# A change to a kernel

A Trainium2 kernel in raw Bass. Each change is traced through the code before it is run; then its result is given, and at the end why.

## The inputs

From the reference program:

~~~python
kernel_name = 'mk_metaformer_d4_conv_nchw256_r4_7f69bf'
~~~

The reference program's inputs, by name, type and shape:

~~~text
x: float32 [16, 64, 16, 16]
L0_conv_memory: float32 [1, 64, 1, 16]
L0_conv_W_qkv: float32 [384, 64]
L0_conv_W_out: float32 [64, 128]
L0_conv_b_out: float32 [64]
L0_conv_ln_g: float32 [64]
L0_conv_ln_b: float32 [64]
L0_ffn_router_w: float32 [8, 64]
L0_ffn_w1: float32 [8, 682, 64]
L0_ffn_w2: float32 [8, 64, 682]
L0_ffn_w3: float32 [8, 682, 64]
L1_conv_q1_w: float32 [32, 32]
L1_conv_q1_b: float32 [32]
L1_conv_q2_w: float32 [32, 32]
L1_conv_q2_b: float32 [32]
L1_conv_k1_w: float32 [32, 32]
L1_conv_k1_b: float32 [32]
L1_conv_k2_w: float32 [32, 32]
L1_conv_k2_b: float32 [32]
L1_conv_v1_w: float32 [32, 32]
L1_conv_v1_b: float32 [32]
L1_conv_v2_w: float32 [32, 32]
L1_conv_v2_b: float32 [32]
L1_conv_proj1_w: float32 [32, 32]
L1_conv_proj1_b: float32 [32]
L1_conv_proj2_w: float32 [32, 32]
L1_conv_proj2_b: float32 [32]
L1_conv_logit_scale: float32 [8, 1, 1]
L1_conv_mlp_w1: float32 [32, 2]
L1_conv_mlp_b1: float32 [32]
L1_conv_mlp_w2: float32 [8, 32]
L1_ffn_gate_w: float32 [64, 8]
L1_ffn_gate_b: float32 [8]
L1_ffn_W1: float32 [8, 64, 128]
L1_ffn_b1: float32 [8, 128]
L1_ffn_W2: float32 [8, 128, 64]
L1_ffn_b2: float32 [8, 64]
L2_conv_W: float32 [64, 64]
L2_conv_bias: float32 [64]
L2_ffn_Wg: float32 [64, 8]
L2_ffn_bg: float32 [8]
L2_ffn_W1: float32 [8, 64, 256]
L2_ffn_b1: float32 [8, 256]
L2_ffn_W2: float32 [8, 256, 64]
L2_ffn_b2: float32 [8, 64]
L3_conv_W: float32 [64, 64, 3, 3]
L3_ffn_router_w: float32 [8, 64]
L3_ffn_w1: float32 [8, 64, 64]
L3_ffn_b1: float32 [8, 64]
L3_ffn_w2: float32 [8, 64, 64]
L3_ffn_b2: float32 [8, 64]
~~~

## The kernel

This version passes the check below. Parts that the changes do not touch are left out, as marked.

~~~python
from contextlib import ExitStack
import numpy as np
import concourse.bass as bass
from concourse import mybir
F32 = mybir.dt.float32
F16 = mybir.dt.float16
BF16 = mybir.dt.bfloat16
ALU = mybir.AluOpType
ACT = mybir.ActivationFunctionType
AX = mybir.AxisListType
P = 128
C = 64
KC = C + 1
B = 16
SIDE = 16
N = SIDE * SIDE
T = B * N
NT = T // P
TPG = 4
GROUPS = NT // TPG
# ... lines 21 to 46 left out
        self.sem, self.eng, self.base, self.k, self.i, self.per, self.start = sem, None, 0, 0, None, 0, 0
# ... lines 48 to 63 left out
def metaformer(nc, x, ident, wt_rank, selector_d, sort_d, rows_d, slots_d, L0, F0, L1, F1, L2, F2, L3, F3, out):
    ctx = ExitStack()
    with ctx:
        def sb(name, shape, dt=F32):
            return ctx.enter_context(nc.sbuf_tensor(name + "_sb", shape, dt))
        def sem(name):
            return ctx.enter_context(nc.semaphore(name))
        ps = ctx.enter_context(nc.psum_tensor("ps", [P, 8, BANK], F32))
# ... lines 72 to 74 left out
        idn = sb("idn", [P, P])
# ... lines 76 to 101 left out
        rel_bias = sb("rel_bias", [P, 2, HEADS1, N])
# ... lines 103 to 114 left out
        b_ps, b_act, b_dram = (sem(f"bias_{n}") for n in ("ps", "act", "dram"))
# ... lines 116 to 153 left out
        def norm_stage(eps, stacked=False, prepare=None, beside=None):
# ... lines 155 to 160 left out
            def wide(v, s):
                return v.unsqueeze(2).broadcast_to((P, s.stop - s.start, C))
            with nc.Block() as block:
                if n0 == 0:
                    @block.sync
                    def _(sp):
# ... lines 167 to 169 left out
                        load(sp, "const", idn[:, :], ident)
# ... lines 171 to 177 left out
                        load(sp, "f", ln_rows[:, :, :], L0[4].unsqueeze(0).broadcast_to((P, 3, C)))
# ... lines 179 to 225 left out
                def _(act):
# ... lines 227 to 243 left out
                    if stacked:
                        for k in range(GROUPS):
                            act.wait_ge(s_turned, GROUPS * n0 + k + 1)
                            nc.scalar.activation(x16[0:C, k * GTOK:(k + 1) * GTOK], ps[0:C, k, :], ACT.Copy,
                                                 scale=TOKEN_SCALE).then_inc(s_high, 1)
                        if n0 == 0:
                            nc.scalar.copy(idn_bf[:, :], idn[:, :])
                            nc.scalar.copy(idn16[:, :], idn[:, :])
# ... lines 252 to 272 left out
                def _(pe):
# ... lines 274 to 285 left out
                    for k in range(GROUPS):
                        if k % (GROUPS // 2) == 0:
                            pe.wait_ge(s_scaled, 2 * n0 + k // (GROUPS // 2) + 1)
                        for t in range(TPG):
                            last = nc.tensor.transpose(ps[0:C, k, t * P:(t + 1) * P],
                                                       xn_tok[:, k * TPG + t, :], idn[:, :])
# ... lines 292 to 300 left out
        class GroupNorm:
# ... lines 302 to 309 left out
            def wide(self, row, g):
                return st[:, row, self.tiles(g)].unsqueeze(2).broadcast_to((P, TPG, C))
# ... lines 312 to 349 left out
            def turn(self, pe, g):
# ... lines 351 to 354 left out
                for t in range(TPG):
                    last = nc.tensor.transpose(ps[0:C, self.bank, t * P:(t + 1) * P], xn_group[:, t, :], idn[:, :])
# ... lines 357 to 359 left out
            def copy(self, act, g):
                act.wait_ge(g_turned, g + (self.n0 + 1))
                if self.stacked:
                    nc.scalar.activation(x16[0:C, self.columns(g)], ps[0:C, self.bank, :], ACT.Copy,
# ... lines 364 to 370 left out
        class GroupNormInPlace(GroupNorm):
# ... lines 372 to 394 left out
            def turn(self, pe, g):
# ... lines 396 to 399 left out
                for t in range(TPG):
                    last = nc.tensor.transpose(self.turned(g)[:, t * P:(t + 1) * P], xn_tok[:, g * TPG + t, :], idn[:, :])
                last.then_inc(g_turned, 1)
            def copy(self, act, g):
                act.wait_ge(g_turned, g + (self.n0 + 1))
                nc.scalar.activation(x16[0:C, self.columns(g)], self.turned(g), ACT.Copy,
# ... lines 406 to 411 left out
        class SortNorm:
            def __init__(self, n0):
                self.base = 2 * n0
            def wide(self, row, q):
                return st[:, row, quarters[q]].unsqueeze(2).broadcast_to((P, NT // 4, C))
# ... lines 417 to 439 left out
        def linear_attention():
# ... lines 441 to 449 left out
            k_exp = sbl("k_exp", [HID0, 2, N + MEM])
# ... lines 451 to 476 left out
            with nc.Block() as block:
                @block.scalar
                def _(act):
                    c = act_chain.on(act)
                    act.wait_ge(loaded["f"], want["f"])
                    nc.scalar.activation(qvk16[:, 0, :], qvk_w[:, :], ACT.Copy, scale=WEIGHT_SCALE).then_inc(l0_setup, 1)
# ... lines 483 to 488 left out
                    def exps(g):
                        act.wait_ge(k_max, g + 1)
                        for b in range(2):
                            nc.scalar.activation(k_exp[:, b, 0:N], kp[:, b, :], ACT.Exp, scale=UNSCALE,
                                                 bias=nk_max[:, b, 1:2], accum_out=k_sum[:, b, 0:1])
                            last = nc.scalar.activation(k_exp[:, b, N:], k_mem[:, :], ACT.Exp,
# ... lines 495 to 499 left out
                    def take_values(g):
                        act.wait_ge(values_ps, g + 1)
                        nc.scalar.activation(v_tok[:, :, :], v_ps, ACT.Copy, scale=UNSCALE).then_inc(v_copied, 1)
# ... lines 503 to 528 left out
                def _(pe):
# ... lines 530 to 548 left out
                    def turn_keys(g):
                        pe.wait_ge(k_exped, g + 1)
                        for b in range(2):
                            for j in range(2):
                                nc.tensor.transpose(ps[:, 3, (2 * b + j) * P:(2 * b + j + 1) * P],
                                                    k_exp[:, b, j * P:(j + 1) * P], idn[:, :])
                            last = nc.tensor.transpose(ps[0:MEM, 4, b * P:(b + 1) * P],
                                                       k_exp[:, b, N:], idn[:, :])
                        last.then_inc(kt_ps, 1)
                    def turn_queries(g):
                        pe.wait_ge(q_ready, g + 1)
                        for t in range(TPG):
                            last = nc.tensor.transpose(ps[:, 7, t * P:(t + 1) * P],
                                                       q_tok[:, t, :, :].rearrange("p h d -> p (h d)"), idn[:, :])
# ... lines 563 to 610 left out
                def _(pool):
                    c = pool_chain.on(pool)
                    pool.wait_ge(loaded["f"], want["f"])
                    def rows(r):
                        return ln_rows[:, r, :].unsqueeze(1).broadcast_to((P, TPG, C))
                    def finish(g):
# ... lines 617 to 628 left out
                        nc.gpsimd.tensor_tensor(y_fin[:, :, :], y_tok[:, 0, :, :],
                                                y_st[:, 3, :].unsqueeze(2).broadcast_to((P, TPG, C)),
# ... lines 631 to 638 left out
                def _(dve):
# ... lines 640 to 646 left out
                    def wide4(v, n=C):
                        return v.unsqueeze(2).broadcast_to((P, TPG, n))
                    def rows(r):
                        return ln_rows[:, r, :].unsqueeze(1).broadcast_to((P, TPG, C))
# ... lines 651 to 663 left out
                    def maxima(g):
# ... lines 665 to 673 left out
                        nc.vector.tensor_tensor(q_tok[:, :, :, :], q_ps,
                                                q_st[:, 0, :, :].unsqueeze(3).broadcast_to((P, TPG, HEADS0, DH0)),
# ... lines 676 to 679 left out
                    def query_ready(g):
                        c.link(nc.vector.reciprocal(q_st[:, 1, :, :], q_st[:, 0, :, :]))
                        nc.vector.tensor_tensor(q_tok[:, :, :, :], q_tok[:, :, :, :],
                                                q_st[:, 1, :, :].unsqueeze(3).broadcast_to((P, TPG, HEADS0, DH0)),
# ... lines 684 to 688 left out
                    def masked(g):
                        dve.wait_ge(ctx_ps, g + 1)
                        nc.vector.tensor_tensor(ctx_t[:, :, :],
                                                ps[:, 5, 0:2 * P].rearrange("p (b d) -> p b d", b=2),
                                                head_mask[:, :].unsqueeze(1).broadcast_to((P, 2, HID0)),
# ... lines 694 to 754 left out
        def split_weights(chunks, engines, only=None):
# ... lines 756 to 766 left out
            if act is not None:
                for n, (src, col) in enumerate(chunks):
# ... lines 769 to 773 left out
                    nc.scalar.activation(w16[:, 0, col:col + width], w_stage[:, m % 4 * STAGE:m % 4 * STAGE + width],
                                         ACT.Copy, scale=WEIGHT_SCALE).then_inc(w_high, 1)
# ... lines 776 to 794 left out
        def route(dve, c, bank, gating):
# ... lines 796 to 798 left out
            mx, r1, total, top, inv, inv2 = (rs[:, n, :] for n in range(6))
            def wide(v):
                return v.unsqueeze(2).broadcast_to((P, NT, E))
            ranks = rank[:, :].unsqueeze(1).broadcast_to((P, NT, E))
            c.link(nc.vector.tensor_scalar(logits, ps[:, bank, 0:NT * E].rearrange(
                "p (t e) -> p t e", e=E), UNSCALE, None, ALU.mult))
            c.link(nc.vector.tensor_tensor(logits, logits, router_b[:, :].unsqueeze(1).broadcast_to((P, NT, E)),
# ... lines 806 to 822 left out
            if gating == "two":
                c.link(nc.vector.reciprocal(inv, top))
            else:
                c.link(nc.vector.reciprocal(inv, total))
            if gating == "floor":
                c.link(nc.vector.tensor_tensor(top, top, inv, ALU.mult))
                c.link(nc.vector.tensor_scalar(top, top, 1e-12, None, ALU.max))
                c.link(nc.vector.reciprocal(inv2, top))
                c.link(nc.vector.tensor_tensor(inv, inv, inv2, ALU.mult))
            c.link(nc.vector.tensor_tensor(hot1, hot1, wide(inv), ALU.mult))
# ... lines 833 to 837 left out
        def half_wide(v):
            return v.unsqueeze(2).broadcast_to((P, NT // 2, E))
        half_ranks = rank[:, :].unsqueeze(1).broadcast_to((P, NT // 2, E))
# ... lines 841 to 850 left out
        def half_logits(dve, c, h, bank):
# ... lines 852 to 854 left out
            c.link(nc.vector.scalar_tensor_tensor(logits, at_ps, UNSCALE,
                                                  router_b[:, :].unsqueeze(1).broadcast_to((P, NT // 2, E)),
# ... lines 857 to 876 left out
        def half_floor(c, h):
            (_, _, hot1, _, _, _), (_, _, total, top, inv, inv2) = half_tables(h)
            c.link(nc.vector.reciprocal(inv, total))
            c.link(nc.vector.tensor_tensor(top, top, inv, ALU.mult))
            c.link(nc.vector.tensor_scalar(top, top, 1e-12, None, ALU.max))
            c.link(nc.vector.reciprocal(inv2, top))
            c.link(nc.vector.tensor_tensor(inv, inv, inv2, ALU.mult))
            c.link(nc.vector.tensor_tensor(hot1, hot1, half_wide(inv), ALU.mult))
# ... lines 885 to 903 left out
        def late_experts(tiles_per_expert, func, gating, F, norm):
# ... lines 905 to 956 left out
            with nc.Block() as block:
# ... lines 958 to 963 left out
                def _(pe):
# ... lines 965 to 993 left out
                    def turn(p, pair, g):
                        pe.wait_ge(y_copied, pair + y0)
                        for t in range(TPG):
                            last = nc.tensor.transpose(ps[:, y_bank(p, pair), t * P:(t + 1) * P],
                                                       y_sb[:, p % 2, t * P:(t + 1) * P], idn[:, :])
# ... lines 999 to 1039 left out
                def _(dve):
                    c = dve_chain.on(dve)
                    route(dve, c, LOGITS, gating)
                    def add(p, pair, g):
                        tiles = bass.ds(g * TPG, TPG)
                        dve.wait_ge(yt_ps, pair + t0)
                        nc.vector.tensor_tensor(
                            gated[:, :, :, :], ps[:, y_bank(p, pair), :].rearrange("p (t a c) -> p t a c", t=TPG, a=2),
                            gates[:, tiles, 2 * p:2 * p + 2].unsqueeze(3).broadcast_to((P, TPG, 2, C)),
# ... lines 1049 to 1067 left out
        def experts(tiles, func, F):
# ... lines 1069 to 1112 left out
            with nc.Block() as block:
                @block.tensor
                def _(pe):
# ... lines 1116 to 1158 left out
                    def step(i, k):
# ... lines 1160 to 1164 left out
                        if (g := group_of(k, i, Y_TURN)) is not None:
# ... lines 1166 to 1168 left out
                            for t in range(TPG):
                                last = nc.tensor.transpose(ps[:, YT, t * P:(t + 1) * P],
                                                           y_sb[:, t * P:(t + 1) * P], idn[:, :])
# ... lines 1172 to 1244 left out
        def cast_small(act, dve, biases):
            n = at["cast"]
            if act is not None:
                act.wait_ge(loaded["f"], want["f"])
                nc.scalar.activation(router16[:, 0, :], router_w[:, :], ACT.Copy, scale=WEIGHT_SCALE).then_inc(s_cast, 1)
# ... lines 1250 to 1274 left out
        def routed_experts():
# ... lines 1276 to 1287 left out
            def split_high(act, n):
                act.wait_ge(w_loaded[n % 2], 32 * (n // 2 + 1))
                nc.scalar.activation(w16[:, 0, n * CHUNK0:(n + 1) * CHUNK0],
                                     w_stage[:, n % 2 * CHUNK0:(n % 2 + 1) * CHUNK0], ACT.Copy,
# ... lines 1292 to 1362 left out
            with nc.Block() as block:
# ... lines 1364 to 1381 left out
                def _(act):
# ... lines 1383 to 1391 left out
                    nc.scalar.copy(iota16[:, :, :], iota.unsqueeze(2).broadcast_to((P, P, 2)))
                    nc.scalar.activation(turn16[:, :], iota[:, 0:TOPK * NT], ACT.Copy, bias=1.0).then_inc(s_prepared, 1)
# ... lines 1394 to 1403 left out
                    for n in range(LIST_CHUNKS):
                        act.wait_ge(s_hot, n + 1)
                        nc.scalar.activation(coded[:, n % 2, :, 0, :, :], hot_col[:, n % 2, :, :, :], ACT.Copy,
# ... lines 1407 to 1439 left out
                    for h, s in enumerate(halves):
                        act.wait_ge(y_loaded[h], 32)
                        for t in range(s.start, s.stop):
                            last = nc.scalar.activation(sq[:, t, :], sq[:, t, :], ACT.Copy, scale=gates[:, 1, t:t + 1])
# ... lines 1444 to 1480 left out
                def _(dve):
                    c = dve_chain.on(dve)
                    def wide(v, n):
                        return v.unsqueeze(2).broadcast_to((P, NT // 2, n))
                    def wide_all(v):
                        return v.unsqueeze(2).broadcast_to((P, NT, E))
# ... lines 1487 to 1507 left out
                    mx, r1, total, top, inv, inv2 = (rs[:, n, :] for n in range(6))
                    ranks = rank[:, :].unsqueeze(1).broadcast_to((P, NT, E))
# ... lines 1510 to 1535 left out
                    c.link(nc.vector.tensor_tensor(more[:, :, :],
                                                   ps[:, PREFIX, E:2 * E].unsqueeze(2).broadcast_to((P, E, NT // 2)),
                                                   steps.unsqueeze(1).broadcast_to((P, E, NT // 2)), ALU.is_gt))
                    c.link(nc.vector.tensor_reduce(own, more[:, :, :], AX.X, ALU.add))
                    c.link(nc.vector.tensor_tensor(earlier[:, :, :], lower, own.unsqueeze(1).broadcast_to((P, E, E)), ALU.mult))
# ... lines 1541 to 1543 left out
                    c.link(nc.vector.tensor_tensor(rest, ranked, base.unsqueeze(1).broadcast_to((P, NT, E)), ALU.add))
# ... lines 1545 to 1557 left out
                    def of_chunk(v, n, rows):
                        return v[:, n * PER_CHUNK:(n + 1) * PER_CHUNK].rearrange(
                            "p (m n) -> p m n", n=2).unsqueeze(2).broadcast_to((P, PAIRS, rows, 2))
                    def every_pair(rows):
                        return iota16[:, 0:rows, :].unsqueeze(1).broadcast_to((P, PAIRS, rows, 2))
# ... lines 1563 to 1582 left out
                    c.link(nc.vector.tensor_tensor(ends[:, :, :], iota[0:1, 0:NB].unsqueeze(2).broadcast_to((1, NB, E - 1)),
                                                   last_[0:1, 0:E - 1].unsqueeze(1).broadcast_to((1, NB, E - 1)), ALU.is_ge))
# ... lines 1585 to 1593 left out
                    c.link(nc.vector.reciprocal(inv, total))
                    c.link(nc.vector.tensor_tensor(top, top, inv, ALU.mult))
                    c.link(nc.vector.tensor_scalar(top, top, 1e-9, None, ALU.add))
                    c.link(nc.vector.reciprocal(inv2, top))
                    c.link(nc.vector.tensor_tensor(inv, inv, inv2, ALU.mult))
                    c.link(nc.vector.tensor_tensor(gates[:, :, :], gates[:, :, :],
                                                   inv.unsqueeze(1).broadcast_to((P, TOPK, NT)), ALU.mult))
# ... lines 1601 to 1768 left out
        def attention():
# ... lines 1770 to 1798 left out
            o_ch = w2[0:KC, 5 * GTOK:5 * GTOK + N]
# ... lines 1800 to 1805 left out
            class Beside:
                def sync(self, sp):
                    load(sp, "l1", qkv_w[:, :], L1["qkv_w"])
                    load(sp, "l1", proj_w[:, :], L1["proj_w"])
                    load(sp, "l1", scale[:, :], L1["scale"].unsqueeze(0).broadcast_to((P, 2 * HEADS1)))
                    load_small(sp, F1)
                def vector(self, dve):
# ... lines 1813 to 1815 left out
                    for n in range(3):
                        w = qkv_w[0:C, n * C:(n + 1) * C]
                        nc.vector.tensor_tensor(w, w, idn[0:C, 0:C], ALU.add)
# ... lines 1819 to 1842 left out
            with nc.Block() as block:
# ... lines 1844 to 1918 left out
                def _(dve):
# ... lines 1920 to 1929 left out
                    def invert(p):
# ... lines 1931 to 1937 left out
                        c.link(nc.vector.tensor_tensor(
                            y, y, scale[:, :].unsqueeze(1).broadcast_to((P, 2 * TPG, 2 * HEADS1)), ALU.mult))
                    def split_parts(g):
                        low, part = lows[:, g % 2, :, :], parts[g % 2]
                        tiles = slice(g * TPG, (g + 1) * TPG)
                        c.link(nc.vector.tensor_tensor(
                            low.rearrange("p t (h d) -> p t h d", d=DH1),
                            qk[:, tiles, :].rearrange("p t (h d) -> p t h d", d=DH1),
                            norm[:, 1, tiles, :].unsqueeze(3).broadcast_to((P, TPG, 2 * HEADS1, DH1)), ALU.mult))
# ... lines 1947 to 1976 left out
            pick = idn[:, :].rearrange("p (s v) -> p s v", v=VPAD)[:, :, 0:VW]
            def o_view(q):
                return ps[:, 6 + q, 0:2 * HEADS1 * VW].rearrange("p (h v) -> p h v", v=VW)
            def o_turned(q):
                return ps[0:C, 6 + q, N:2 * N]
# ... lines 1982 to 2010 left out
            with nc.Block() as block:
# ... lines 2012 to 2020 left out
                def _(pe):
                    def scores(k, i):
# ... lines 2023 to 2027 left out
                        for a in range(2):
                            for u in range(2):
                                r = 32 * (unit[1] % 4 + u)
                                last = nc.tensor.matmul(
                                    ps[:, (k + u) % SB, a * N:(a + 1) * N],
# ... lines 2033 to 2037 left out
                    def step(i, k):
# ... lines 2039 to 2046 left out
                        if (unit := units(k, i, 0)) is not None:
                            pe.wait_ge(exped, unit[0] + 2)
                            for u in range(2):
                                for a in range(2):
                                    for m in range(2):
                                        last = nc.tensor.transpose(ps[:, 4 + u, (2 * a + m) * P:(2 * a + m + 1) * P],
                                                                   prob[(k + u) % RING][:, a, m * P:(m + 1) * P], idn[:, :])
# ... lines 2054 to 2080 left out
                        if (b := image(k, i, O_TURN)) is not None:
# ... lines 2082 to 2084 left out
                            for j in range(2):
                                last = nc.tensor.transpose(o_turned(q)[:, j * P:(j + 1) * P],
                                                           o_tok[:, j, :, :].rearrange("p h d -> p (h d)"), idn[:, :])
# ... lines 2088 to 2117 left out
                            nc.scalar.activation(tok_sq[:, (k - O_SQUARE) // UPI % 2, :, :],
                                                 centred[:, bass.ds(b * 2, 2), :], ACT.Square).then_inc(s_squared, 1)
                    stream(act, step, first=2)
                @block.gpsimd
                def _(pool):
                    c = pool_chain.on(pool)
                    for b in range(B):
                        tiles = slice(2 * b, 2 * b + 2)
                        pool.wait_ge(s_var, norm0 + b + 1)
                        c.link(nc.gpsimd.tensor_tensor(st[:, 3, tiles], st[:, 2, tiles],
                                                       neg_half[:, :].broadcast_to((P, 2)), ALU.pow))
                        c.link(nc.gpsimd.tensor_tensor(scaled, centred[:, tiles, :],
                                                       st[:, 3, tiles].unsqueeze(2).broadcast_to((P, 2, C)), ALU.mult))
                        c.link(nc.gpsimd.tensor_copy(xs_halves[:, tiles, 0:C], scaled))
                        c.link(nc.gpsimd.tensor_tensor(xs_halves[:, tiles, C:2 * C], scaled, xs_halves[:, tiles, 0:C],
                                                       ALU.subtract))
                @block.vector
                def _(dve):
                    c = dve_chain.on(dve)
                    def step(i, k):
                        if (unit := units(k, i, 0)) is not None:
                            nt, hp = unit[1] // 4, unit[1] % 4
                            if units(k, i, -RING) is not None:
                                dve.wait_ge(pt_ps, unit[0] + (1 - RING))
                            dve.wait_ge(s_ps, unit[0] + 1)
                            dve.sem_inc(scores_seen, 1)
                            for a in range(2):
                                last = nc.vector.tensor_tensor_reduce(
                                    out=prob[k % RING][:, a, :], in0=ps[:, k % SB, a * N:(a + 1) * N],
                                    in1=rel_bias[:, nt, hp + 4 * a, :], scale=1.0, scalar=3e38,
                                    op0=ALU.add, op1=ALU.min, accum_out=nmax[:, k % RING, a:a + 1])
                            last.then_inc(shifted, 1)
                        if (unit := units(k, i, -5)) is not None and k % 2:
                            dve.wait_ge(pt_ps, unit[0] + 1)
                            nc.vector.tensor_copy(prob_t[:, (k - 5) % 4, :], ps[:, 4, :]).then_inc(pt_dve, 1)
                        if (b := image(k, i, O_HEADS)) is not None:
                            dve.wait_ge(o_ps, b + 1)
                            nc.vector.tensor_copy(o_heads[:, :], ps[:, 6 + (k - O_HEADS) // UPI % 2, :]
                                                  ).then_inc(heads_copied, 1)
                        if (b := image(k, i, O_NORM)) is not None:
                            view = o_view((k - O_NORM) // UPI % 2)
                            dve.wait_ge(view_ps, b + 1)
                            nc.vector.reciprocal(inv_sum[:, :], view[:, :, DH1]).then_inc(sums_inverted, 1)
                            dve.wait_ge(sums_inverted, b + 1)
                            nc.vector.tensor_tensor(o_tok[:, :, :, :].rearrange("p t h d -> p (t h) d"), view[:, :, 0:DH1],
                                                    inv_sum[:, :].unsqueeze(2).broadcast_to((P, 2 * HEADS1, DH1)),
                                                    ALU.mult).then_inc(o_ready, 1)
                        if (b := image(k, i, O_ADD)) is not None:
                            dve.wait_ge(out_ps, b + 1)
                            xb = x_tok[:, bass.ds(b * 2, 2), :]
                            nc.vector.tensor_tensor(xb, xb, o_out((k - O_ADD) // UPI % 2), ALU.add).then_inc(out_added, 1)
                        if (b := image(k, i, O_CENTRE)) is not None:
                            tiles = bass.ds(b * 2, 2)
                            dve.wait_ge(out_added, b + 1)
                            nc.vector.tensor_reduce(st[:, 0, tiles], x_tok[:, tiles, :], AX.X, ALU.add,
                                                    negate=True).then_inc(tokens_summed, 1)
                            dve.wait_ge(tokens_summed, b * 2 + 1)
                            nc.vector.scalar_tensor_tensor(
                                centred[:, tiles, :], st[:, 0, tiles].unsqueeze(2).broadcast_to((P, 2, C)), 1.0 / C,
                                x_tok[:, tiles, :], ALU.mult, ALU.add).then_inc(s_centred, 1)
                        if (b := image(k, i, O_VARIANCE)) is not None:
                            tiles = bass.ds(b * 2, 2)
                            dve.wait_ge(s_squared, b + (norm0 + 1))
                            nc.vector.tensor_reduce(st[:, 1, tiles], tok_sq[:, (k - O_VARIANCE) // UPI % 2, :, :],
                                                    AX.X, ALU.add).then_inc(tokens_summed, 1)
                            dve.wait_ge(tokens_summed, b * 2 + 2)
                            nc.vector.tensor_scalar(st[:, 2, tiles], st[:, 1, tiles], TOKEN_SCALE ** -2 / C,
                                                    1e-5 * TOKEN_SCALE ** -2, ALU.mult, ALU.add).then_inc(s_var, 1)
                    stream(dve, step, first=2)
        image_o_ps, image_o_copied, image_ot_ps, image_added = (
            sem(f"image_{n}") for n in ("o_ps", "o_copied", "ot_ps", "added"))
        images = dict(convolution=GROUPS, added=0)
        def similarity():
            map_w = sbl("map_w", [KC, C])
            x_two = sbl("x2_two", [P, 2, GTOK])
            ones = sbl("x2_ones", [P, P])
            inv_sq = sbl("inv_sq", [P, NT])
            diag = sbl("inv_sq_diag", [P, 2, TPG, P])
            tx = sbl("tx", [P, 2, TPG, C])
            dots = sbl("dots", [P, TPG, N])
# ... lines 2198 to 2205 stand in the diff
            norm = GroupNormInPlace(1e-5, [5] * 5 + [0, 1, 2])
            STEPS = GROUPS + 4
            CHUNKS = len(chunks_of(F2))
            PREPARE = (7, 9)
            with nc.Block() as block:
                @block.sync
                def _(sp):
                    load(sp, "maps", map_w[:, :], L2)
                    load_small(sp, F2)
                    prepare_experts(F2, sp=sp)
                @block.gpsimd
                def _(pool):
# ... lines 2218 to 2245 stand in the diff
                            act.wait_ge(relu_square, 2 * g)
                        nc.scalar.activation(dots[:, :, :], ps[:, g % 2 * 2:g % 2 * 2 + 2, :].rearrange(
                            "p b (t n) -> p (b t) n", n=N), ACT.Relu).then_inc(relu_square, 1)
                        if g >= 2:
                            act.wait_ge(o_ps, g - 1)
                        act.wait_ge(relu_square, 2 * g + 1)
                        nc.scalar.activation(dots_sq[:, g % 2, :, :], dots[:, :, :], ACT.Square).then_inc(relu_square, 1)
                    def mapped(g):
# ... lines 2254 to 2262 stand in the diff
                            act.wait_ge(o_ps, s)
# ... lines 2264 to 2277 stand in the diff
                                    split_weights(chunks_of(F2), (None, act, None), only=n)
                        if s == PREPARE[-1]:
                            cast_small(act, None, False)
                @block.tensor
                def _(pe):
                    def products(g):
                        cols = slice(g * GTOK, (g + 1) * GTOK)
                        x_one = xn_ch[0:C, cols]
                        pe.wait_ge(x_doubled, g + 1)
                        if g >= 2:
                            pe.wait_ge(relu_square, 2 * (g - 2) + 1)
                        for j in range(2):
                            nc.tensor.matmul(ps[:, g % 2 * 2, j * N:(j + 1) * N], x_one[:, j * P:(j + 1) * P],
                                             x_one[:, 0:N], start=True, stop=True)
                            last = nc.tensor.matmul(ps[:, g % 2 * 2 + 1, j * N:(j + 1) * N],
                                                    x_two[C:P, g % 2, N + j * P:N + (j + 1) * P],
                                                    x_two[C:P, g % 2, N:2 * N], start=True, stop=True)
                        last.then_inc(dot_ps, 1)
                    def inverse(g):
                        pe.wait_ge(diag_ready, g + 1)
                        if g == 0:
# ... lines 2299 to 2304 stand in the diff
                        if g >= 1:
                            pe.wait_ge(tx_copied, g)
                        for t in range(TPG):
                            last = nc.tensor.matmul(ps[:, 6, t * C:(t + 1) * C],
                                                    xn_ch[:, g * GTOK + t * P:g * GTOK + (t + 1) * P],
                                                    map_w[:, :], start=True, stop=True)
                        last.then_inc(tx_ps, 1)
                    def turn(g):
                        pe.wait_ge(o_copied, g + 1)
                        if g >= 1:
                            pe.wait_ge(added_o, g)
                        for j in range(2):
                            last = nc.tensor.transpose(ps[:, 7, N + j * P:N + (j + 1) * P],
                                                       o_ch[:, j * P:(j + 1) * P], idn[:, :])
                        last.then_inc(ot_ps, 1)
                    def out(g):
                        pe.wait_ge(tx_copied, g + 1)
                        pe.wait_ge(sim, g + 1)
                        pe.sem_inc(pe_passed, 1)
                        for j in range(2):
                            for b in range(2):
                                last = nc.tensor.matmul(ps[b * C:(b + 1) * C, 7, 0:N], tx[:, g % 2, 2 * b + j, :],
                                                        dots_sq[:, g % 2, 2 * b + j, :], start=(j == 0), stop=(j == 1),
                                                        skip_group_check=True)
                        last.then_inc(o_ps, 1)
                    products(0)
                    inverse(0)
                    pe.wait_ge(loaded["maps"], want["maps"])
                    mapped(0)
                    products(1)
                    for s in range(STEPS):
                        if 0 <= s - 1 < GROUPS:
                            turn(s - 1)
                        if s + 1 < GROUPS:
                            inverse(s + 1)
                            mapped(s + 1)
                        if s + 2 < GROUPS:
                            products(s + 2)
                        if 0 <= s - 3 < GROUPS:
                            norm.turn(pe, s - 3)
                        if s < GROUPS:
                            out(s)
                @block.vector
                def _(dve):
                    c = dve_chain.on(dve)
                    def scale_rows(g):
# ... lines 2351 to 2365 stand in the diff
                    def add(g):
                        dve.wait_ge(ot_ps, g + 1)
                        xg = x_tok[:, g * TPG:(g + 1) * TPG, :].rearrange("p (b j) c -> p b j c", b=2)
                        for b in range(2):
                            last = nc.vector.tensor_tensor(
                                xg[:, b, :, :], xg[:, b, :, :],
                                ps[:, 7, N:2 * N].rearrange("p (j b c) -> p b j c", j=2, b=2)[:, b, :, :], ALU.add)
                        last.then_inc(added_o, 1)
                        dve.wait_ge(added_o, g + 1)
                    rstd, squares = st[:, 3, :], st[:, 1, :]
                    c.link(nc.vector.tensor_tensor(inv_sq[:, :], rstd, rstd, ALU.mult))
                    c.link(nc.vector.tensor_tensor(inv_sq[:, :], inv_sq[:, :], squares, ALU.mult))
                    c.link(nc.vector.tensor_scalar(inv_sq[:, :], inv_sq[:, :], 1e-30, None, ALU.max))
                    nc.vector.reciprocal(inv_sq[:, :], inv_sq[:, :]).then_inc(inverted, 1)
                    nc.vector.memset(ones[:, :], 1.0).then_inc(inverted, 1)
                    dve.wait_ge(inverted, 1)
                    for s in range(STEPS + 1):
                        if s < GROUPS:
                            scale_rows(s)
                        if 0 <= s - 3 < GROUPS:
                            norm.scale(dve, s - 3)
                        if 0 <= s - 4 < GROUPS:
                            norm.low(dve, s - 4)
                        if 0 <= s - 1 < GROUPS:
                            add(s - 1)
                            norm.sum(dve, s - 1)
                        if 0 <= s - 2 < GROUPS:
                            norm.sum_squares(dve, s - 2)
                        if 0 <= s - 1 < GROUPS:
                            norm.centre(dve, s - 1)
                        if 0 <= s - 2 < GROUPS:
                            norm.variance(dve, s - 2)
                        if s < GROUPS:
                            similar(s)
                        if s in PREPARE:
                            for n in range(CHUNKS):
                                if n * 2 // CHUNKS == PREPARE.index(s):
                                    split_weights(chunks_of(F2), (None, None, dve), only=n)
                        if s == PREPARE[-1]:
                            cast_small(None, dve, False)
            images["added"] += GROUPS
            at["chunks"] += CHUNKS
            at["cast"] += 1
        def convolution():
            TAPS = 5
            cw = sbl("conv_w", [P, TAPS, C])
            clip = sbl("conv_clip", [P, TAPS, C])
            sign = sbl("conv_sign", [P, TAPS, C])
            img = sbl("conv_img", [P, 2, 2, 2, PADS, SIDE])
            o_ch = sbl("conv_o_ch", [P, 2, N])
            signed, filled_act, filled_pool, w_ready, cleared = (
                sem(f"l3_{n}") for n in ("signed", "filled_act", "filled_pool", "w_ready", "cleared"))
            o_ps, o_copied, ot_ps, added = image_o_ps, image_o_copied, image_ot_ps, image_added
            n0, a0 = images["convolution"], images["added"]
            norm = GroupNormInPlace(1e-5, [2, 3] * 3 + [5, 6])
            OB = (0, 1, 4)
            STEPS = GROUPS + 4
            LOGITS = 7
            def fill(copy, g, q, b):
                src = xn_ch[0:C, bass.ds(g * GTOK + b * N, N)].rearrange("c (i j) -> c i j", j=SIDE)
                copy(img[0:C, q, b, 0, 1:SIDE + 1, 1:], src[:, :, :SIDE - 1])
                copy(img[C:P, q, b, 0, 1:SIDE + 1, :], src)
                copy(img[0:C, q, b, 1, 1:SIDE + 1, :SIDE - 1], src[:, :, 1:])
                return copy(img[C:P, q, b, 1, 0:SIDE, :SIDE - 1], src[:, :, 1:])
            with nc.Block() as block:
                @block.sync
                def _(sp):
                    load(sp, "maps", cw[:, :, :], L3)
                    load_small(sp, F3)
                    prepare_experts(F3, sp=sp)
                @block.gpsimd
                def _(pool):
                    pool.wait_ge(cleared, 1)
                    fill(nc.gpsimd.tensor_copy, 0, 0, 1).then_inc(filled_pool, 1)
                    for s in range(STEPS):
                        if s + 1 < GROUPS:
                            if s >= 1:
                                pool.wait_ge(o_ps, n0 + s)
                            if s >= 3:
                                norm.powered(pool, s - 3)
# ... lines 2446 to 2450 left out
                def _(act):
# ... lines 2452 to 2455 left out
                    for s in range(STEPS + 1):
# ... lines 2457 to 2464 left out
                        if s < GROUPS:
                            act.wait_ge(o_ps, n0 + s + 1)
                            nc.scalar.copy(o_ch[:, s % 2, :], ps[:, OB[s % 3], 0:N]).then_inc(o_copied, 1)
# ... lines 2468 to 2472 left out
                def _(pe):
                    pe.wait_ge(w_ready, 1)
                    def turn(g):
                        pe.wait_ge(o_copied, n0 + g + 1)
                        for j in range(2):
                            last = nc.tensor.transpose(ps[:, OB[g % 3], N + j * P:N + (j + 1) * P],
                                                       o_ch[:, g % 2, j * P:(j + 1) * P], idn[:, :])
                        last.then_inc(ot_ps, 1)
                    def products(g):
# ... lines 2482 to 2486 left out
                        for tap, (side, dy) in enumerate(((0, 0), (0, 1), (0, 2), (1, 0), (1, 2))):
                            for b in range(2):
                                last = nc.tensor.matmul(
                                    ps[b * C:(b + 1) * C, OB[g % 3], 0:N], cw[:, tap, :],
# ... lines 2491 to 2504 left out
                def _(dve):
# ... lines 2506 to 2515 left out
                    def add(g):
                        dve.wait_ge(ot_ps, n0 + g + 1)
                        xg = x_tok[:, g * TPG:(g + 1) * TPG, :].rearrange("p (b j) c -> p b j c", b=2)
                        turned = ps[:, OB[g % 3], N:2 * N].rearrange("p (j b c) -> p b j c", j=2, b=2)
# ... lines 2520 to 2576 left out
def layouts(a):
# ... lines 2578 to 2581 left out
    def diag(a_, b_):
# ... lines 2583 to 2590 left out
    before = (np.arange(E)[:, None] > np.arange(E)[None]).astype(f).reshape(1, -1)
# ... lines 2592 to 2619 left out
    def qkv(n):
        return rows(diag(a[f"L1_conv_{n}1_w"].T, a[f"L1_conv_{n}2_w"].T),
# ... lines 2622 to 2683 left out
~~~

## The check

Each version is built for the chip and then run in the instruction-level simulator with its race detector on. The run must end, and the outputs must be finite and agree with the reference within bounds. A version can fail by a data race, a semaphore race, a deadlock, NaN or inf, wrong values, a read of memory that it has not written, or a refusal by the build. The simulator fills memory that was never written with NaN and refuses most reads of bytes that still belong to an earlier tile.

## Change 1, to the kernel above

~~~diff
--- before.py
+++ after.py
@@ -2198,8 +2198,8 @@
             dots_sq = sbl("dots_sq", [P, 2, TPG, N])
             inv = sbl("inv_norms", [P, TPG, N])
             o_ch = sbl("o2_ch", [P, N])
-            inverted, x_doubled, diag_ready, inv_ps, inv_taken, dot_ps, relu_square = (
-                sem(f"l2_{n}") for n in ("inverted", "x_doubled", "diag_ready", "inv_ps", "inv_taken",
+            inverted, inv_scaled, x_doubled, diag_ready, inv_ps, inv_taken, dot_ps, relu_square = (
+                sem(f"l2_{n}") for n in ("inverted", "inv_scaled", "x_doubled", "diag_ready", "inv_ps", "inv_taken",
                                          "dot_ps", "relu_square"))
             tx_ps, tx_copied, sim = (sem(f"l2_{n}") for n in ("tx_ps", "tx_copied", "sim"))
             o_ps, o_copied, ot_ps, added_o = image_o_ps, image_o_copied, image_ot_ps, image_added
@@ -2218,28 +2218,43 @@
                     def double(g):
                         nc.gpsimd.tensor_copy(x_two[C:P, g % 2, :],
                                               xn_ch[0:C, g * GTOK:(g + 1) * GTOK]).then_inc(x_doubled, 1)
+                    def diagonal(g):
+                        if g >= 2:
+                            pool.wait_ge(inv_ps, g - 1)
+                        pool.wait_ge(inverted, 1)
+                        nc.gpsimd.tensor_tensor(
+                            diag[:, g % 2, :, :], idn[:, :].unsqueeze(1).broadcast_to((P, TPG, P)),
+                            inv_sq[:, g * TPG:(g + 1) * TPG].unsqueeze(2).broadcast_to((P, TPG, P)),
+                            ALU.mult).then_inc(diag_ready, 1)
                     double(0)
+                    pool.wait_ge(x_doubled, 1)
+                    diagonal(0)
+                    pool.wait_ge(diag_ready, 1)
                     double(1)
+                    pool.wait_ge(x_doubled, 2)
+                    diagonal(1)
                     for s in range(STEPS):
                         if s + 2 < GROUPS:
                             pool.wait_ge(dot_ps, s + 1)
                             if s >= 3:
                                 norm.powered(pool, s - 3)
+                            pool.wait_ge(diag_ready, s + 2)
                             double(s + 2)
+                            pool.wait_ge(x_doubled, s + 3)
+                            diagonal(s + 2)
                         if 0 <= s - 2 < GROUPS:
-                            pool.wait_ge(x_doubled, min(s + 3, GROUPS))
+                            pool.wait_ge(diag_ready, min(s + 3, GROUPS))
                             norm.power(pool, s - 2)
                 @block.scalar
                 def _(act):
-                    def diagonal(g):
-                        if g >= 2:
-                            act.wait_ge(inv_ps, g - 1)
+                    def scale_rows(g):
                         act.wait_ge(inverted, 1)
-                        for t in range(TPG):
+                        act.wait_ge(inv_taken, g + 1)
+                        for t in range(2, TPG):
                             n = g * TPG + t
-                            last = nc.scalar.activation(diag[:, g % 2, t, :], idn[:, :], ACT.Copy,
+                            last = nc.scalar.activation(inv[:, t, :], ps[:, 4, N:2 * N], ACT.Copy,
                                                         scale=inv_sq[:, n:n + 1])
-                        last.then_inc(diag_ready, 1)
+                        last.then_inc(inv_scaled, 1)
                     def square_dots(g):
                         act.wait_ge(dot_ps, g + 1)
                         if g >= 1:
@@ -2254,9 +2269,8 @@
                         act.wait_ge(tx_ps, g + 1)
                         nc.scalar.copy(tx[:, g % 2, :, :], ps[:, 6, 0:TPG * C].rearrange("p (t c) -> p t c", t=TPG)
                                        ).then_inc(tx_copied, 1)
-                    diagonal(0)
                     square_dots(0)
-                    diagonal(1)
+                    scale_rows(0)
                     mapped(0)
                     for s in range(STEPS + 1):
                         if 0 <= s - 1 < GROUPS:
@@ -2264,14 +2278,13 @@
                             nc.scalar.copy(o_ch[:, :], ps[:, 7, 0:N]).then_inc(o_copied, 1)
                         if s + 1 < GROUPS:
                             square_dots(s + 1)
-                        if s + 2 < GROUPS:
-                            diagonal(s + 2)
-                        if s + 1 < GROUPS:
                             mapped(s + 1)
                         if 0 <= s - 3 < GROUPS:
                             norm.copy(act, s - 3)
                         if 0 <= s - 1 < GROUPS:
                             norm.square(act, s - 1)
+                        if s + 1 < GROUPS:
+                            scale_rows(s + 1)
                         if s in PREPARE:
                             for n in range(CHUNKS):
                                 if n * 2 // CHUNKS == PREPARE.index(s):
@@ -2299,6 +2312,7 @@
                             pe.wait_ge(inverted, 2)
                         if g >= 1:
                             pe.wait_ge(inv_taken, g)
+                            pe.wait_ge(inv_scaled, g)
                         nc.tensor.matmul(ps[:, 4, :], ones[:, :], diag[:, g % 2, :, :].rearrange("p t n -> p (t n)"),
                                          start=True, stop=True).then_inc(inv_ps, 1)
                     def mapped(g):
@@ -2351,15 +2365,13 @@
                         dve.wait_ge(inv_ps, g + 1)
                         if g >= 1:
                             dve.wait_ge(sim, g)
-                        for b in range(2):
-                            last = nc.vector.tensor_tensor(
-                                inv[:, 2 * b:2 * b + 2, :],
-                                ps[:, 4, b * N:(b + 1) * N].unsqueeze(1).broadcast_to((P, 2, N)),
-                                inv_sq[:, g * TPG + 2 * b:g * TPG + 2 * b + 2].unsqueeze(2).broadcast_to((P, 2, N)),
-                                ALU.mult)
-                        last.then_inc(inv_taken, 1)
+                        nc.vector.tensor_tensor(
+                            inv[:, 0:2, :], ps[:, 4, 0:N].unsqueeze(1).broadcast_to((P, 2, N)),
+                            inv_sq[:, g * TPG:g * TPG + 2].unsqueeze(2).broadcast_to((P, 2, N)),
+                            ALU.mult).then_inc(inv_taken, 1)
                     def similar(g):
                         dve.wait_ge(inv_taken, g + 1)
+                        dve.wait_ge(inv_scaled, g + 1)
                         dve.wait_ge(relu_square, 2 * g + 2)
                         nc.vector.scalar_tensor_tensor(dots_sq[:, g % 2, :, :], inv[:, :, :], 1e16,
                                                        dots_sq[:, g % 2, :, :], ALU.min, ALU.mult).then_inc(sim, 1)
~~~

### Trace

1. Hunks in order.
 - Semaphores: `inv_scaled` is added beside `inverted`, with the names in matching order.
 - Pool: `diagonal(g)` moves here as one multiply into `diag[:, g % 2]`, incrementing `diag_ready`. New waits on `x_doubled` and `diag_ready` surround it, and the wait before `norm.power` changes semaphore.
 - Act: `diagonal` goes. `scale_rows(g)` reads `ps[:, 4, N:2 * N]`, writes `inv[:, 2:4]` and increments `inv_scaled`.
 - Act loop: `scale_rows(0)` stands before `mapped(0)`, and `scale_rows(s + 1)` ends the common part of each trip.
 - PE: `inverse` gains `pe.wait_ge(inv_scaled, g)`.
 - DVE: `scale_rows` keeps only `inv[:, 0:2]` from bank 4 columns 0:N. `similar` gains a wait on `inv_scaled`.

2. Operand legality. The Pool multiply has `idn` broadcast over TPG and `inv_sq` broadcast over P, both [128, 4, 128] fp32 in SBUF, with its output in SBUF. The Trainium skill's PSUM page bars GpSimd from PSUM, and nothing here is PSUM. Act reads bank 4, [128, 256] fp32, and writes SBUF with a [P, 1] scale. That operand form was already used by the old `diagonal`, and ScalarE may read PSUM. No new tensor appears. One semaphore is added; the total is not printed.

3. Values. Old DVE for b=1 gave inv[:, 2..3] = ps[:, 4, N:2N] times inv_sq[g*4+2..3]. New Act for t=2,3 uses n = g*4+t and the same columns. DVE keeps t=0,1 with `inv_sq[:, g * TPG:g * TPG + 2]`. All four rows are covered once. The diagonal is idn[p, c] * inv_sq[p, 4g+t], as before.

4. First reads of `inv_sq` and `ones`. DVE's reciprocal takes `inverted` to 1 and the memset to 2. Pool and Act wait for 1. Could the memset supply that 1 first? The VectorE queue is strict FIFO and both increments come from it, so the first is the reciprocal's. PE waits for 2 before inverse(0).

5. `diag` reuse. diagonal(2) writes slot 0 after `pool.wait_ge(inv_ps, 1)`, so inverse(0) has read it. diagonal(7) waits for inv_ps 6, inverse(5), slot 1. Reads: inverse(g) keeps `pe.wait_ge(diag_ready, g + 1)`, and only Pool increments that semaphore, once per group.

6. Order among Pool instructions. The GPSIMD page warns that consecutive Pool instructions are no barrier between cores. Here no neighbour reads another's output: double writes x_two and diagonal writes diag. Waits still separate them. After double(0) comes x_doubled 1; after diagonal(0), diag_ready 1; then x_doubled 2. At s=0, `diag_ready, s + 2` = 2 matches diagonals 0 and 1; x_doubled 3 follows double(2). At s=5 these are 7 and 8. Before `norm.power`, min(s+3, 8) is 5 at s=2, with diagonals 0..4 issued, and 8 from s=5 on. All counts are reachable, and each is the full number issued, so earlier doubles are complete too. The bodies of `norm.power` and `powered` are left out; their relative order is unchanged.

7. Bank 4 between DVE and Act. The PSUM page says two engines reading one bank and quadrant collide even when both read. Can DVE's 0:N read overlap Act's N:2N read? Act waits for `inv_taken, g + 1`, incremented by DVE's completed read of group g. DVE's next read needs inv_ps g+2, hence inverse(g+1), which waits for inv_scaled g+1 after Act's second read. The two alternate strictly. PE's write of bank 4 for g waits for inv_taken g and inv_scaled g, so both readers are done. ScalarE is FIFO, so the increment on t=3 covers t=2.

8. `inv` reuse. Act's write for g must follow similar(g-1). Act itself has no `sim` wait. However, inv_taken g+1 comes from an instruction behind `dve.wait_ge(sim, g)`, so the order is transitive. similar(g) waits for both halves, inv_taken g+1 and inv_scaled g+1.

9. Waits lost on Act: `inv_ps, g - 1` from the removed `diagonal`. Did `tx` or `o_ch` rely on it? tx[g % 2] is reread by out(g-2). `square_dots(g)` waits for o_ps g-1, which is out(g-2), and still precedes mapped(g). `o_ch` is rewritten at trip s after o_ps s, which is out(s-1), behind turn(s-2) on PE. `dots_sq` is guarded by that same o_ps wait. Nothing depended on the removed one.

10. Deadlock, start. DVE raises inverted. Pool does double(0), diagonal(0), double(1), diagonal(1), with no PE dependence. PE does products(0), inverse(0), mapped(0), products(1). DVE scale_rows(0) gives inv_taken 1. Act does square_dots(0), scale_rows(0) with inv_scaled 1, mapped(0). DVE similar(0) has inv_taken 1, inv_scaled 1 and relu_square 2, so sim is 1. PE at s=0: inverse(1) needs diag_ready 2, inv_taken 1 and inv_scaled 1, all present. mapped(1) follows; products(2) needs x_doubled 3, from Pool trip 0 after dot_ps 1. out(0) follows.

11. Middle trip, s=4. PE inverse(5) needs inv_scaled 5, from Act scale_rows(4) ending Act trip 3. That trip needs o_ps 3, dot_ps 5, tx_ps 5, the turned group 0 (PE trip 3) and DVE centre(2) (DVE trip 3). It then needs inv_taken 5, at the start of DVE trip 4. DVE reaches that after similar(3), which needs inv_scaled 4 from Act trip 2, and needs inv_ps 5 from PE trip 3. PE trip 3's inverse(4) needs inv_scaled 4, from Act trip 2 as well. Every dependence points to an earlier trip or an earlier place in the same one.

12. Could the late `scale_rows` on Act block DVE in its own trip? In DVE trip 4, add(3) needs PE turn(3), which needs Act's o_copy in trip 4, behind Act scale_rows(4). That needs only inv_taken 5, issued first in DVE trip 4. No cycle. Pool trip 4 diagonal(6) needs inv_ps 5, inverse(4), from PE trip 3; products(6) in PE trip 4 needs x_doubled 7, issued before that diagonal. Pool trip 3, finishing with power(1), needs variance(1) of DVE trip 3.

13. Last trips. Act scale_rows(7) runs at s=6 and none after; DVE scale_rows(7) and similar(7) are at s=7, expecting inv_scaled 8, which is met. The weight splitting of PREPARE trips 7 and 9 comes after all scaling on Act and on DVE (in DVE trip 7, behind `similar(7)`), so no new wait falls within the weight-splitting handshake.

14. Weighing. The riskiest new access is Act's read of bank 4 and write of `inv` without its own `sim` or `inv_ps` wait. It is closed by `act.wait_ge(inv_taken, g + 1)` together with DVE's `dve.wait_ge(sim, g)` and PE's `pe.wait_ge(inv_scaled, g)`. The unprinted semaphore total and norm bodies leave a small residue. The forecast is a pass.

Verdict before the run: it passes the check (chance of passing: 91 in 100).

### Result

The version passed the check. It also gave the right result on a Trainium2 chip.

## Why change 1 passed

A near version failed with a data race:

~~~text
PsumBankConflict: PSUM bank conflict (core 0): Activation READ(ps) and the earlier DVE READ(ps) both use PSUM bank 4, partitions 0-31, and nothing orders them: the earlier instruction is DVE instruction #1403 and engine Activation is only synchronized with DVE instructions through #1402.
Prior Instruction I-16561 : DVE TensorTensor wait:S[l2_inv_ps]>=1 out=[dt.float32@inv_norms_stage5_set:[[1024, 128], [1, 512]]] in=[dt.float32@ps_set+2048:[[4096, 128], [0, 2], [1, 256]], dt.float32@inv_sq_stage5_set:[[32, 128], [1, 2], [0, 256]]] op=AluOpType.mult  update:S[l2_inv_taken]++1
[cut]
~~~

From that version to this one:

~~~diff
--- before.py
+++ after.py
@@ -2250,7 +2250,5 @@
                     def scale_rows(g):
                         act.wait_ge(inverted, 1)
-                        act.wait_ge(inv_ps, g + 1)
-                        if g >= 1:
-                            act.wait_ge(sim, g)
+                        act.wait_ge(inv_taken, g + 1)
                         for t in range(2, TPG):
                             n = g * TPG + t
~~~

Bank 4 now has two readers. DVE `scale_rows` reads `ps[:, 4, 0:N]` and Act `scale_rows` reads `ps[:, 4, N:2 * N]`. The columns differ but the bank and partitions are the same, and the Trainium skill's PSUM page says two engines collide there even when both only read.

`act.wait_ge(inv_taken, g + 1)` holds Act until DVE's read of group g is complete. In the other direction, DVE's read of g+1 waits for `inv_ps`. That comes from `inverse(g + 1)`, held by `pe.wait_ge(inv_scaled, g)` in its own numbering, so Act's read of g is over.

The near version had Act wait for `inv_ps, g + 1` (and `sim, g`). That orders Act behind PE's matmul, not behind DVE's read of the same group. Its message names exactly this pair: Activation READ(ps) against DVE instruction #1403, I-16561, with `l2_inv_ps` >= 1, hence group 0. Activation was synchronized with DVE only through #1402.

Dropping the `sim` wait is safe. Group g's `inv_taken` increment comes from a DVE multiply issued behind `dve.wait_ge(sim, g)`, so `similar(g - 1)` has finished reading `inv` before Act overwrites rows 2 and 3.

The trace in hindsight. The forecast was right. Step 7 decided it: it asked whether the two reads of bank 4 can overlap and showed strict alternation through `inv_taken`, `inv_ps` and `inv_scaled`. Step 8 closed the reuse of `inv` through the transitive `sim` wait, and steps 10 to 13 traced the semaphore counts without a cycle. One sentence was false: step 11 ends by saying that every dependence points to an earlier trip or an earlier place in the same one, yet Act's `scale_rows(4)` at the end of trip 3 waits for `inv_taken` 5, which DVE raises at the start of trip 4, as the same step says. There is still no cycle, because what DVE needs to reach that multiply does not depend on Act's `scale_rows(4)`. The result settles the doubts of step 14 over the unprinted semaphore total and norm bodies, as far as this build and run go; step 6 and the end of step 12 touch those left-out bodies.

To carry over. When half of a PSUM bank's evacuation moves to a second engine, check that each reader waits for the other reader's completion and not only for the matmul, since disjoint columns of one bank still collide. Check also that the next matmul into the bank waits for both.
